# A change to a kernel

A Trainium2 kernel in Tile. Each change is traced through the code before it is run; then its result is given, and at the end why.

## The inputs

The reference program's inputs, by name, type and shape:

~~~text
L0_attn_x: float32 [2, 2048, 256]
L0_attn_ln_gamma: float32 [256]
L0_attn_ln_beta: float32 [256]
L0_attn_W_in: float32 [1024, 256]
L0_attn_conv_w: float32 [512, 1, 4]
L0_attn_conv_b: float32 [512]
L0_attn_W_out: float32 [256, 512]
L0_attn_A: float32 [16, 16]
L0_attn_Bm: float32 [16, 512]
L0_attn_Cm: float32 [16, 512]
L0_ffn_Wq: float32 [256, 512]
L0_ffn_bq: float32 [512]
L0_ffn_bn_gamma: float32 [64]
L0_ffn_bn_beta: float32 [64]
L0_ffn_sub_key0: float32 [32, 32]
L0_ffn_sub_key1: float32 [32, 32]
L0_ffn_expert_down: float32 [256, 256]
L0_ffn_expert_up: float32 [256, 256]
L1_attn_Wq: float32 [256, 256]
L1_attn_bq: float32 [256]
L1_attn_Wk: float32 [256, 256]
L1_attn_bk: float32 [256]
L1_attn_Wv: float32 [256, 256]
L1_attn_bv: float32 [256]
L1_attn_Wo: float32 [256, 256]
L1_attn_bo: float32 [256]
L1_ffn_gate_w: float32 [8, 256]
L1_ffn_gate_b: float32 [8]
L1_ffn_w1: float32 [8, 256, 1024]
L1_ffn_b1: float32 [8, 1024]
L1_ffn_w2: float32 [8, 1024, 256]
L1_ffn_b2: float32 [8, 256]
~~~

## The kernel

This version passes the check below. Parts that the changes do not touch are left out, as marked.

~~~python
from contextlib import ExitStack
import numpy as np
import concourse.bass as bass
import concourse.tile as tile
from concourse import mybir
from concourse._compat import with_exitstack
F32 = mybir.dt.float32
I32 = mybir.dt.int32
AF = mybir.ActivationFunctionType
ALU = mybir.AluOpType
AX = mybir.AxisListType
PSUM = bass.MemoryType.PSUM
DRAM = bass.MemoryType.DRAM
P = 128
B, L, D = 2, 2048, 256
T = B * L
NT = T // P
SW = 512
NST = T // SW
TPS = SW // P
SPB = L // SW
EPS = 1e-5
DI, DS, DC = 512, 16, 4
NI = DI // P
TAU = 4
NBLK = SW // TAU
PERIOD, SLOT = 68.0, 17.0
PLAN = dict(
    n2=-10, n2T=-5.5, v=-0.5, e=3, x0=2.5, c0=7, x1=10, c1=14, x2=17, c2=21,
    x3=22, c3=37, r0=9, r1=12.5, r2=16.5, r3=20, s=25, n1=8, n1T=13, z0=23,
    z1=32, z2=42, z3=48, y0=32, y1=38, y2=44, y3=50, rs=46, o0=59, o1=63.5,
    q0=31, q1=34, q2=41, q3=41, g0=51, g1=61, root0=50, root1=68, root2=85, root3=102,
    tile=57, turn=81, up=101.5, ls=145, xn1=151.5, bo=158, xn1T=156.5, gate=162, choose=171, count=185,
    place=193, sent0=198, sent1=205, sent2=206, sent3=212,
)
ZW = 2048
NPC = 2
PH, PQ, PK = 8, 64, 32
PE_N = 256
SENT = -5.0
GONE = -1e30
# ... lines 42 to 52 stand in the diff
def layers_kernel(
    ctx: ExitStack,
    tc: tile.TileContext,
    x: bass.AP,
    w_in: bass.AP,
    wx_nat: bass.AP,
    a_nat: bass.AP,
    a_tr: bass.AP,
    bm_tr: bass.AP,
    cm: bass.AP,
    w_out: bass.AP,
    wq0: bass.AP,
    key0: bass.AP,
    key1: bass.AP,
    e_down: bass.AP,
    e_up: bass.AP,
    w_rope: bass.AP,
    wv: bass.AP,
    bv: bass.AP,
    wo: bass.AP,
    bo: bass.AP,
    gate_w: bass.AP,
    gate_b: bass.AP,
    w1: bass.AP,
# ... lines 77 to 83 left out
):
    nc = tc.nc
    V, S, G, PE = nc.vector, nc.scalar, nc.gpsimd, nc.tensor
    keep = ctx.enter_context(tc.tile_pool(name="keep", bufs=1))
    dram = ctx.enter_context(tc.tile_pool(name="dram", bufs=1, space=DRAM))
# ... lines 89 to 92 left out
    pp = keep.tile([P, PP_N], F32, name="pp")
# ... lines 94 to 98 left out
    for st in range(NST):
        nc.sync.dma_start(xr[:, st * TPS:(st + 1) * TPS, :], x_t[:, st * TPS:(st + 1) * TPS, :])
        if st == 0:
            nc.sync.dma_start(pp, pp_in)
            nc.sync.dma_start(small, c_small)
    G.memset(nhalf, -0.5)
    ident = mats[:, M_ID, :]
    def col(c, n=1):
        return pp[:, c:c + n]
    buf = dram.tile([E * CAP, D], F32, name="buf")
    eout = dram.tile([E * CAP, D], F32, name="eout")
    def transposed(psum_pool, src, dc, tag="tp"):
        ps = psum_pool.tile([P, SW], F32, tag=tag, name="ps_tp")
        for k in range(TPS):
            PE.transpose(ps[:, k * P:(k + 1) * P], src[:, k, dc * P:(dc + 1) * P], ident)
        return ps
    with tc.tile_pool(name="xt", bufs=1) as xt:
        xnT1 = xt.tile([P, 2, T], F32, name="xnT1")
        with ExitStack() as c1:
            wp = c1.enter_context(tc.tile_pool(name="l0_w", bufs=1))
            w_in_sb = wp.tile([P, 2, 2 * DI], F32, name="w_in_sb")
            w_out_sb = wp.tile([P, NI, D], F32, name="w_out_sb")
            wq_sb = wp.tile([P, 2, PH * PQ], F32, name="wq_sb")
            down_sb = wp.tile([P, 2, PE_N], F32, name="down_sb")
            up_sb = wp.tile([P, 2, D], F32, name="up_sb")
            gate_sb = wp.tile([P, 2, E], F32, name="gate_sb")
            gb = wp.tile([P, E], F32, name="gb")
            bo_b = wp.tile([P, D], F32, name="bo_b")
            cpad = wp.tile([P, TAU, DI], F32, name="cpad")
            bw = wp.tile([P, 2, 32], F32, name="bw")
            lt = wp.tile([P, P], F32, name="lt")
            tt = wp.tile([DS, TAU, 32], F32, name="tt")
            pw = wp.tile([DS, 12, DS], F32, name="pw")
            dg = wp.tile([P, NPC, DC, P], F32, name="dg")
            kb = wp.tile([P, P], F32, name="kb")
            bn_a = wp.tile([P, 1], F32, name="bn_a")
            bn_b = wp.tile([P, NI], F32, name="bn_b")
            cnt = wp.tile([P, E], F32, name="cnt")
            s1 = wp.tile([P, NT], F32, name="s1")
            b1 = wp.tile([P, NT], F32, name="b1")
            s1p = wp.tile([P, NT], F32, name="s1p")
            s2 = wp.tile([P, NT], F32, name="s2")
            b2n = wp.tile([P, NT], F32, name="b2n")
            halo, carry = [], []
            for b in range(B):
                halo.append(wp.tile([P, NI, DC - 1], F32, name=f"halo{b}"))
                carry.append(wp.tile([DS, 1], F32, name=f"carry{b}"))
            with ExitStack() as c0:
                wk = c0.enter_context(tc.tile_pool(name="s_k", bufs=1))
                ps1 = c0.enter_context(tc.tile_pool(name="s_p1", bufs=1, space=PSUM))
                ps2 = c0.enter_context(tc.tile_pool(name="s_p2", bufs=2, space=PSUM))
# ... lines 150 to 167 left out
                nc.scalar.dma_start(gb, gate_b.partition_broadcast(P))
                nc.scalar.dma_start(bo_b, bo.partition_broadcast(P))
# ... lines 170 to 173 left out
                for b in range(B):
# ... lines 175 to 180 left out
                for i in range(2):
                    xg.append(wk.tile([P, TPS, D + 1], F32, name=f"xg{i}"))
# ... lines 183 to 186 left out
                def gather_rows(st):
                    ts = slice(st * TPS, (st + 1) * TPS)
# ... lines 189 to 195 left out
                    G.tensor_scalar(s1[:, ts], v, EPS, None, ALU.add)
                    G.tensor_tensor(s1[:, ts], s1[:, ts], h, ALU.pow)
                    V.scalar_tensor_tensor(b1[:, ts], m, -1.0, s1[:, ts], ALU.mult, ALU.mult)
                    for k in range(TPS):
                        t = st * TPS + k
                        S.activation(
                            xg[st % 2][:, k, 0:D], xr[:, t, :], AF.Identity, bias=b1[:, t:t + 1], scale=s1[:, t:t + 1]
                        )
                    r2 = wk.tile([P, TPS], F32, name="r2", bufs=2)
                    G.tensor_tensor(r2, v, s1[:, ts], ALU.mult)
                    G.tensor_tensor(r2, r2, s1[:, ts], ALU.mult)
                    G.tensor_scalar(r2, r2, EPS, None, ALU.add)
                    G.tensor_tensor(r2, r2, h, ALU.pow)
                    G.tensor_tensor(s2[:, ts], s1[:, ts], r2, ALU.mult)
                    G.tensor_tensor(b2n[:, ts], b1[:, ts], r2, ALU.mult)
                    G.tensor_scalar(s1p[:, ts], s1[:, ts], 1.0, None, ALU.add)
# ... lines 212 to 223 left out
                def powers():
# ... lines 225 to 228 left out
                    V.tensor_copy(id32[:, 0:DS], ident[:DS, :DS])
# ... lines 230 to 233 left out
                    for r, k in enumerate((2, 4, 6, 8)):
# ... lines 235 to 237 left out
                    V.tensor_copy(t4[:, 3, 0:DS], ident[:DS, :DS])
# ... lines 239 to 262 left out
                    for i in range(NPC):
                        for k in range(DC):
                            V.tensor_scalar(dg[:, i, k, :], ident, col(PP_CW + DC * i + k), None, ALU.mult)
                    yield
                todo = powers()
                for st in range(NST):
                    gather_rows(st)
                    for _ in range(2):
                        next(todo, None)
# ... lines 272 to 274 left out
                kt = wk.tile([P, P], F32, name="kt")
                k2 = wk.tile([P, 1], F32, name="k2")
                G.memset(kn, 0.0)
                for q, src in enumerate((key0, key1, key0, key1)):
                    nc.sync.dma_start(kn[q * PK:(q + 1) * PK, q * PK:(q + 1) * PK], src)
                V.tensor_tensor(kt, kn, kn, ALU.mult)
                V.tensor_reduce(k2, kt, AX.X, ALU.add)
                V.tensor_scalar(k2, k2, 1e-24, None, ALU.max)
                G.tensor_tensor(k2, k2, nhalf[:, 0:1], ALU.pow)
                V.tensor_scalar(kn, kn, k2, None, ALU.mult)
                ps = ps1.tile([P, SW], F32, tag="mm", name="ps_mm")
                PE.transpose(ps[:, :P], kn, ident)
                V.tensor_copy(kb, ps[:, :P])
                gm = wk.tile([P, 2, D + 1], F32, name="gm")
                V.tensor_scalar(gm[:, 0, :], psg, 1.0 / T, None, ALU.mult)
                V.tensor_scalar(gm[:, 1, P:], psh, 1.0 / T, None, ALU.mult)
                ps = ps1.tile([P, SW], F32, tag="mm", name="ps_mm")
                PE.transpose(ps[:, :P], gm[:, 0, P:D], ident)
                V.tensor_copy(gm[:, 1, 0:P], ps[:, :P])
                wgw = wk.tile([P, 2, PH * PQ], F32, name="wgw")
                for o in range(2):
# ... lines 296 to 300 left out
                    V.tensor_tensor(wgw[:, o, :], ps, wq_sb[:, o, :], ALU.mult)
                psm = ps1.tile([P, 2 * NI], F32, tag="st", name="ps_st")
                one = mats[:, M_ONE, 0:1]
                for m in range(NI):
                    ms = slice(m * P, (m + 1) * P)
                    for dc in range(2):
                        PE.matmul(
                            psm[:, m:m + 1], wq_sb[:, dc, ms], gm[:, dc, D:], start=(dc == 0), stop=(dc == 1)
                        )
                    for dc in range(2):
                        PE.matmul(
                            psm[:, NI + m:NI + m + 1], wgw[:, dc, ms], one, start=(dc == 0), stop=(dc == 1)
# ... lines 313 to 317 left out
                V.tensor_tensor(dev, mq[:, 0:NI], mq[:, 0:NI], ALU.mult)
                V.tensor_tensor(mq[:, NI:], mq[:, NI:], dev, ALU.subtract)
                V.tensor_scalar(mq[:, NI:], mq[:, NI:], 0.0, None, ALU.max)
                V.tensor_tensor(mq[:, 0:NI], mq[:, 0:NI], col(PP_BQ, NI), ALU.add)
                V.tensor_reduce(acc1[:, 0:1], mq[:, 0:NI], AX.X, ALU.add)
# ... lines 323 to 327 left out
                V.tensor_tensor(dev, dev, dev, ALU.mult)
                V.tensor_tensor(dev, dev, mq[:, NI:], ALU.add)
                V.tensor_reduce(acc1[:, 1:2], dev, AX.X, ALU.add)
# ... lines 331 to 334 left out
                V.tensor_tensor(bn_a, acc1[:, 2:3], col(PP_BNG), ALU.mult)
                V.tensor_scalar(bn_b, col(PP_BQ, NI), mean, bn_a, ALU.subtract, ALU.mult)
                V.tensor_scalar(bn_b, bn_b, col(PP_BNB), None, ALU.add)
            for n in range(E * CAP * D // (P * ZW)):
                nc.sync.dma_start(buf_z[n], zero)
            wk = c1.enter_context(tc.tile_pool(name="l0_k", bufs=1))
            ps1 = c1.enter_context(tc.tile_pool(name="l0_p1", bufs=1, space=PSUM))
            ps2 = c1.enter_context(tc.tile_pool(name="l0_p2", bufs=2, space=PSUM))
            NG16 = PH * 2
            sc2 = []
            for i in range(2):
                sc2.append(wk.tile([P, NG16, PK + 4], F32, name=f"sc{i}"))
# ... lines 347 to 349 left out
            def at(t, f, *args):
                plan.append((t, len(plan), f, args))
            def mamba(st, t0):
                b = st // SPB
                rows = xr[:, st * TPS:(st + 1) * TPS, :]
                h = {}
                def affine(dst, src, k, bias, scale):
                    t = st * TPS + k
                    S.activation(dst[:, k, :], src[:, k, :], AF.Identity, bias=bias[:, t:t + 1], scale=scale[:, t:t + 1])
                def rows_twice(k):
# ... lines 360 to 362 left out
                    affine(h["xn2"], rows, k, b2n, s2)
                def rows_twice_turned(dc):
                    h["tp"] = transposed(ps1, h["xn2"], dc)
                def rows_twice_taken(dc):
                    S.activation(
                        h["xn2T"][:, dc, :], h["tp"], AF.Identity, bias=col(PP_BETA + dc), scale=col(PP_GAMMA + dc)
                    )
                def rows_once(k):
# ... lines 371 to 373 left out
                    affine(h["xn"], rows, k, b1, s1)
                def rows_once_turned(dc):
                    h["tp"] = transposed(ps1, h["xn"], dc)
                def rows_once_taken(dc):
                    S.copy(xnTs[st][:, dc, :], h["tp"])
# ... lines 379 to 398 left out
                def x_part(m):
                    xp = h["xp", m] = wk.tile([P, DC - 1 + SW], F32, name="xp", bufs=2)
                    h["xps", m] = proj(m)
                    S.copy(xp[:, 0:DC - 1], halo[b][:, m, :])
                def x_taken(m):
                    xp = h["xp", m]
                    S.copy(xp[:, DC - 1:], h["xps", m])
                    S.copy(halo[b][:, m, :], xp[:, SW:])
# ... lines 407 to 411 left out
                def conv_pe_gate(m):
                    S.activation(h["xc"][:, m, :], h["cp", m], AF.Sigmoid, bias=col(PP_CB + m))
                def conv_pe_end(m):
                    xc = h["xc"][:, m, :]
                    V.scalar_tensor_tensor(xc, h["cp", m], col(PP_CB + m), xc, ALU.add, ALU.mult)
                def conv_dve(m, k):
                    w = PP_CW + DC * m
                    xp = h["xp", m]
                    if k == 0:
                        acc = h["acc", m] = wk.tile([P, SW], F32, name="acc", bufs=2)
                        V.tensor_scalar(acc, xp[:, DC - 1:], col(w + DC - 1), col(PP_CB + m), ALU.mult, ALU.add)
                    else:
                        acc = h["acc", m]
                        V.scalar_tensor_tensor(acc, xp[:, k - 1:k - 1 + SW], col(w + k - 1), acc, ALU.mult, ALU.add)
                def conv_dve_gate(m):
                    S.activation(h["xc"][:, m, :], h["acc", m], AF.Sigmoid)
                def conv_dve_end(m):
                    G.tensor_tensor(h["xc"][:, m, :], h["acc", m], h["xc"][:, m, :], ALU.mult)
# ... lines 430 to 450 left out
                def states():
                    hx = h["hx"]
                    ps = h["sm"] = ps1.tile([P, SW], F32, tag="sm", name="ps_s")
# ... lines 454 to 462 left out
                def z_gate(m):
                    h["sz", m] = wk.tile([P, SW], F32, name="sz", bufs=2)
                    S.activation(h["sz", m], h["zps", m], AF.Sigmoid)
# ... lines 466 to 473 left out
                def y_gate(m):
                    xc = h["xc"][:, m, :]
                    G.tensor_tensor(xc, xc, h["sz", m], ALU.mult)
                def rows_sum(k):
                    affine(rows, rows, k, b1, s1p)
                def out(n):
                    ps = h["o", n] = ps2.tile([P, 2, D], F32, tag="mm", name="ps_o")
                    for k in range(2):
                        c0 = (2 * n + k) * P
                        for m in range(NI):
                            PE.matmul(
                                ps[:, k, :], h["xc"][:, m, c0:c0 + P], w_out_sb[:, m, :],
                                start=(m == 0), stop=(m == NI - 1),
                            )
                def out_end(n):
                    V.tensor_tensor(rows[:, 2 * n:2 * n + 2, :], rows[:, 2 * n:2 * n + 2, :], h["o", n], ALU.add)
                def go(name, f, *args, add=0.0):
                    at(t0 + PLAN[name] + add, f, *args)
# ... lines 492 to 531 left out
            def experts(st, t0):
                tok = slice(st * SW, (st + 1) * SW)
                rows = xr[:, st * TPS:(st + 1) * TPS, :]
# ... lines 535 to 543 left out
                def queries_taken(m):
                    ps = h["qps", m]
                    h["sq", m] = wk.tile([P, SW], F32, name="sq", bufs=2)
                    S.activation(h["sq", m], ps, AF.Square, bias=bn_b[:, m:m + 1], scale=bn_a)
                    S.activation(h["qn"][:, m, :], ps, AF.Identity, bias=bn_b[:, m:m + 1], scale=bn_a)
                def norms(m):
                    if m == 0:
                        h["psn"] = ps1.tile([P, TPS, NG16], F32, tag="ms", name="ps_ms")
                    sq = h.pop(("sq", m))
# ... lines 553 to 569 left out
                def gelus_taken(ec):
                    S.activation(h["gl"][:, ec, :], h["gps", ec], AF.Gelu)
# ... lines 572 to 577 left out
                def cosines_end(k):
                    V.tensor_tensor(
# ... lines 580 to 582 left out
                        ALU.mult,
                    )
                def largest(k, n):
                    if n == 0:
                        h["m8"] = wk.tile([P, NG16, 8], F32, name="m8", bufs=2)
                    for g in range(4 * n, 4 * n + 4):
                        V.max(h["m8"][:, g, :], sc2[k % 2][:, g, 0:PK])
                    if n == 3:
                        V.memset(h["m8"][:, :, 4:8], SENT)
                def exponentials(k):
# ... lines 593 to 595 left out
                    S.activation(h["ex"], sc2[k % 2][:, :, 0:PK], AF.Exp)
                    S.activation(h["e8"], h["m8"][:, :, 0:4], AF.Exp)
# ... lines 598 to 603 left out
                def weights(k):
                    ex = h["ex"]
                    V.scalar_tensor_tensor(ex, h["mr"][:, :, 0:PK], GONE / 10, ex, ALU.is_lt, ALU.mult)
                    sums = wk.tile([P, NG16], F32, name="sums", bufs=2)
                    V.tensor_reduce(sums, h["e8"], AX.X, ALU.add)
# ... lines 609 to 613 left out
                    V.tensor_reduce(t1, e4[:, :, 0, 8:], AX.X, ALU.add)
                    V.tensor_tensor(t1, t1, r2[:, :, 0], ALU.mult)
                    V.tensor_reduce(h["tail"], t1, AX.X, ALU.add)
                    h["e0"] = wk.tile([P, PH, 8], F32, name="e0", bufs=2)
                    V.tensor_tensor(r2[:, :, 0], r2[:, :, 0], r2[:, :, 1], ALU.mult)
                    V.tensor_tensor(
                        h["e0"], e4[:, :, 0, 0:8], r2[:, :, 0].unsqueeze(2).to_broadcast([P, PH, 8]), ALU.mult
                    )
                def products(k, n):
                    hs = slice(n * PH // 2, (n + 1) * PH // 2)
                    prod = wk.tile([P, PH // 2, 8, PK], F32, name="prod", bufs=4)
                    V.tensor_tensor(
# ... lines 626 to 628 left out
                        ALU.mult,
# ... lines 630 to 636 left out
                def pairs_turned(k):
                    ps = h["pt", k] = ps2.tile([P, 2, P], F32, tag="q", name="ps_q")
                    for ec in range(2):
                        for n in range(2):
                            PE.matmul(
                                ps[:, ec, :], h["pf", k, 0][:, n, ec * P:(ec + 1) * P], ident,
                                start=(n == 0), stop=(n == 1),
                            )
                def pairs_end(k):
                    here = slice(k * P, (k + 1) * P)
                    if k % 2 == 0:
                        h["cT"] = wk.tile([P, 2, 2 * P], F32, name="cT", bufs=2)
                    V.tensor_tensor(h["cT"][:, :, (k % 2) * P:(k % 2 + 1) * P], h["pt", k], h["gl"][:, :, here], ALU.mult)
                def up(n):
                    ps = h["up", n] = ps2.tile([P, 2, D], F32, tag="q", name="ps_o")
                    for k in range(2):
                        for ec in range(2):
                            PE.matmul(
                                ps[:, k, :], h["cT"][:, ec, k * P:(k + 1) * P], up_sb[:, ec, :], start=(ec == 0), stop=(ec == 1)
                            )
                def up_end(n):
                    V.tensor_tensor(rows[:, 2 * n:2 * n + 2, :], rows[:, 2 * n:2 * n + 2, :], h["up", n], ALU.add)
# ... lines 659 to 661 left out
                    for k in range(2 * n, 2 * n + 2):
                        V.bn_stats(h["stats"][:, k, :], rows[:, k, :])
                        V.bn_aggr(h["lm"][:, k, :], h["stats"][:, k, :])
                def scales():
# ... lines 666 to 669 left out
                    G.tensor_tensor(ls[:, 1, :], lm[:, :, 0], ls[:, 0, :], ALU.mult)
                    G.tensor_scalar(ls[:, 1, :], ls[:, 1, :], -1.0, None, ALU.mult)
                def normalised(k):
# ... lines 673 to 675 left out
                    S.activation(
                        h["xn1"][:, k, :], rows[:, k, :], AF.Identity, bias=ls[:, 1, k:k + 1], scale=ls[:, 0, k:k + 1]
                    )
                def with_bias():
                    G.tensor_tensor(rows, rows, bo_b.unsqueeze(1).to_broadcast([P, TPS, D]), ALU.add)
                def normalised_turned(dc):
                    h["tp"] = transposed(ps1, h["xn1"], dc)
                def normalised_taken(dc):
                    S.copy(xnT1[:, dc, tok], h["tp"])
                def gates():
                    h["pg"] = ps1.tile([P, TPS, E], F32, tag="ms", name="ps_ms")
                    for k in range(TPS):
                        c0 = st * SW + k * P
                        for dc in range(2):
                            PE.matmul(
                                h["pg"][:, k, :], xnT1[:, dc, c0:c0 + P], gate_sb[:, dc, :],
# ... lines 692 to 697 left out
                def chosen():
# ... lines 699 to 703 left out
                    V.tensor_reduce(r1, lg, AX.X, ALU.max)
                    V.tensor_tensor(el, lg, over_e(r1), ALU.subtract)
                    V.tensor_tensor(oh, lg, over_e(r1), ALU.is_equal)
                    V.tensor_tensor(oh, oh, over_t(small[:, 0:E]), ALU.mult)
                    V.tensor_reduce(r1, oh, AX.X, ALU.max)
                    V.tensor_tensor(oh, oh, over_e(r1), ALU.is_equal)
                def chosen_exp():
                    S.activation(h["el"], h["el"], AF.Exp)
                def counted():
                    pc = h["pc"] = ps1.tile([P, 2, TPS, E], F32, tag="ms", name="ps_ms")
                    oh_f = h["oh"].rearrange("p k e -> p (k e)")
                    for n, m in enumerate((M_TRI, M_ONE)):
                        PE.matmul(pc[:, n].rearrange("p k e -> p (k e)"), mats[:, m, :], oh_f, start=True, stop=True)
                def placed(n):
                    pc, oh = h["pc"], h["oh"]
                    if n == 0:
                        tp = h["tp"] = wk.tile([P, TPS], F32, name="tp")
                        V.tensor_reduce(tp, h["el"], AX.X, ALU.add)
# ... lines 722 to 731 left out
                    V.tensor_tensor(kp, kp, oh, ALU.mult)
                    V.tensor_tensor(base, base, over_t(small[:, E:2 * E]), ALU.add)
                    V.tensor_tensor(base, base, kp, ALU.mult)
                    kept = wk.tile([P, TPS], F32, name="kept")
                    slot = wk.tile([P, TPS], F32, name="slot")
                    V.tensor_reduce(kept, kp, AX.X, ALU.add)
                    V.tensor_reduce(slot, base, AX.X, ALU.add)
                    ts = slice(st * TPS, (st + 1) * TPS)
                    V.tensor_tensor(gscale[:, ts], tp, kept, ALU.mult)
                    V.tensor_copy(slot_g[:, ts], slot)
                    V.tensor_scalar(kept, kept, -1e6, 1e6, ALU.mult, ALU.add)
# ... lines 743 to 750 left out
                def go(name, f, *args, add=0.0):
                    at(t0 + PLAN[name] + add, f, *args)
# ... lines 753 to 756 left out
                go("q3", norms_end, add=6)
# ... lines 758 to 760 left out
                for k in range(TPS):
# ... lines 762 to 765 left out
                    for n in range(4):
                        go("tile", largest, k, n, add=t + 0.8 + 0.7 * n)
# ... lines 768 to 776 left out
                    t = SLOT * 2 * n
                    go("up", up, n, add=t)
                    go("up", up_end, n, add=t + 2.5)
                go("ls", scales)
                for k in range(TPS):
                    go("xn1", normalised, k, add=0.5 * k)
                go("bo", with_bias)
                for dc in range(2):
                    go("xn1T", normalised_turned, dc, add=2 * dc)
                    go("xn1T", normalised_taken, dc, add=2 * dc + 1)
                go("gate", gates)
                go("choose", chosen)
                go("choose", chosen_exp, add=3)
                go("count", counted)
                go("place", placed, 0)
                go("place", placed, 1, add=3)
                for k in range(TPS):
                    go(f"sent{k}", sent, k)
            for st in range(NST):
                mamba(st, st * PERIOD)
                experts(st, st * PERIOD)
            ET = mybir.EngineType
            with tc.manual_schedule(engines={ET.PE, ET.DVE, ET.Activation, ET.Pool}):
                for t, n, f, args in sorted(plan, key=lambda p: p[:2]):
# ... lines 801 to 810 stand in the diff
            wo_sb = wp.tile([P, NG, D], F32, name="wo_sb")
            bv_b = wp.tile([P, D], F32, name="bv_b")
            nc.sync.dma_start(
# ... lines 814 to 855 stand in the diff
                if (i, o) == (0, 0):
                    rope["tab"] = wk.tile([P, 3, SW], F32, name="tab")
                    nc.sync.dma_start(rope["tab"], c_tab[c])
                tab = rope["tab"]
                ps = bank([P, SW])
                for dc in range(2):
                    PE.matmul(ps, wr_sb[:, dc, 2 * i + o, :], xnT1[:, dc, tok], start=(dc == 0), stop=(dc == 1))
                bias = col(PP_RB + 2 * i + o)
                both = ps.unsqueeze(1).to_broadcast([P, 2, SW])
                if o == 0:
                    rope["rot"] = wk.tile([P, 2, SW], F32, name="rot", bufs=2)
                    V.scalar_tensor_tensor(rope["rot"], both, bias, tab[:, 0:2, :], ALU.add, ALU.mult)
                else:
                    rot = rope["rot"]
                    t2 = wk.tile([P, 2, SW], F32, name="t2")
                    V.scalar_tensor_tensor(t2, both, bias, tab[:, 1:3, :], ALU.add, ALU.mult)
                    G.tensor_tensor(rot, rot, t2, ALU.subtract)
                    nc.sync.dma_start(qk_d[b, i].rearrange("z p l -> p z l")[:, :, here], rot)
            def fetch(u, c0, c1):
# ... lines 875 to 881 stand in the diff
            def values(b, g, c):
                ps = bank([P, TPS, P])
                for k in range(TPS):
                    c0 = b * L + c * SW + k * P
                    for dc in range(2):
                        PE.matmul(
                            ps[:, k, :], xnT1[:, dc, c0:c0 + P], wv_sb[:, dc, g * P:(g + 1) * P],
                            start=(dc == 0), stop=(dc == 1),
                        )
                va_h = va[b, g][:, :, 0:8 * (HD + 1)].rearrange("p k (h c) -> p k h c", c=HD + 1)
                V.tensor_tensor(
                    va_h[:, c * TPS:(c + 1) * TPS, :, 0:HD],
                    ps.rearrange("p k (h d) -> p k h d", d=HD),
                    bv_b[:, g * P:(g + 1) * P].rearrange("p (h d) -> p h d", d=HD)
                    .unsqueeze(1).to_broadcast([P, TPS, 8, HD]),
# ... lines 897 to 972 stand in the diff
            def divided(u, qb):
                b, g, z = units[u]
                if z == 0 and qb == 0:
                    ctx_sb[b, g] = wk.tile([P, NKT, 2, 4 * HD], F32, name="ctx_sb")
                a = av_sb.pop((u, qb))
                ps = bank([P, TPS, 4, 32])
                for k in range(TPS):
                    PE.transpose(ps[:, k].rearrange("p j r -> p (j r)"), a[:, k * P:(k + 1) * P], ident)
                rd = wk.tile([P, TPS, 4], F32, name="rd", bufs=2)
                V.reciprocal(rd, ps[:, :, :, HD])
                V.tensor_tensor(
                    ctx_sb[b, g][:, qb * TPS:(qb + 1) * TPS, z, :].rearrange("p k (j d) -> p k j d", d=HD),
                    ps[:, :, :, 0:HD],
                    rd.unsqueeze(3).to_broadcast([P, TPS, 4, HD]),
                    ALU.mult,
                )
            def turned(u, qb):
                b, g, z = units[u]
                ps = bank([P, SW])
                for k in range(TPS):
                    PE.transpose(
                        ps[:, k * P:(k + 1) * P],
                        ctx_sb[b, g][:, qb * TPS + k].rearrange("p z d -> p (z d)"), ident,
                    )
                cT[u, qb] = wk.tile([P, SW], F32, name="cT")
                S.copy(cT[u, qb], ps)
            def added(u, qb, h):
                b, g, z = units[u]
                t0 = b * NKT + qb * TPS + 2 * h
                ps = bank([P, 2, D])
                for k in range(2):
                    PE.matmul(
                        ps[:, k, :], cT[u, qb][:, (2 * h + k) * P:(2 * h + k + 1) * P], wo_sb[:, g, :],
                        start=True, stop=True,
                    )
                V.tensor_tensor(xr[:, t0:t0 + 2, :], xr[:, t0:t0 + 2, :], ps, ALU.add)
# ... lines 1009 to 1061 stand in the diff
        wp = c4.enter_context(tc.tile_pool(name="e_w", bufs=2))
        wk = c4.enter_context(tc.tile_pool(name="e_k", bufs=2))
        ps2 = c4.enter_context(tc.tile_pool(name="e_p", bufs=2, space=PSUM))
        HC = CAP // 2
        b2_b = wp.tile([P, E, D], F32, name="b2_b", bufs=1)
        nc.scalar.dma_start(b2_b.rearrange("p e d -> p (e d)"), b2.rearrange("e d -> (e d)").partition_broadcast(P))
        for e in range(E):
            xe = wk.tile([P, NC, D], F32, name="xe")
            nc.sync.dma_start(xe, buf[e * CAP:(e + 1) * CAP, :].rearrange("(c p) d -> p c d", p=P))
            w1_sb = wp.tile([P, 2, FF], F32, name="w1_sb")
            w2_sb = wp.tile([P, NF, D], F32, name="w2_sb")
            nc.sync.dma_start(w1_sb, w1[e].rearrange("(c p) f -> p c f", p=P))
            nc.sync.dma_start(w2_sb, w2[e].rearrange("(c p) d -> p c d", p=P))
            xeT = wk.tile([P, 2, CAP], F32, name="xeT")
            for dc in range(2):
                for c0, n in ((0, 4), (4, 1)):
                    ps = ps2.tile([P, SW], F32, tag="tp", name="ps_tp")
                    for k in range(n):
                        PE.transpose(ps[:, k * P:(k + 1) * P], xe[:, c0 + k, dc * P:(dc + 1) * P], ident)
                    V.tensor_copy(xeT[:, dc, c0 * P:(c0 + n) * P], ps[:, :n * P])
            hT = wk.tile([P, NF, CAP], F32, name="hT")
            for f in range(NF):
                ps = ps2.tile([P, 2, SW], F32, tag="h", name="ps_h")
                for hf in range(2):
                    for dc in range(2):
# ... lines 1087 to 1090 left out
                S.activation(
                    hT[:, f, :].rearrange("p (h n) -> p h n", h=2), ps[:, :, :HC], AF.Relu,
                    bias=col(PP_B1 + e * NF + f),
# ... lines 1094 to 1103 left out
        for t in range(NT):
# ... lines 1105 to 1109 left out
            V.scalar_tensor_tensor(xr[:, t, :], gt, gscale[:, t:t + 1], xr[:, t, :], ALU.mult, ALU.add)
            if t % TPS == TPS - 1:
                nc.sync.dma_start(out_t[:, t - TPS + 1:t + 1, :], xr[:, t - TPS + 1:t + 1, :])
def _constants():
    f = np.float32
    eye = np.eye(P, dtype=f)
    i = np.arange(P)
    mats = np.zeros((P, 6, P), f)
# ... lines 1118 to 1120 left out
    mats[:, M_MASK] = np.where(i[None, :] > i[:, None], f(MASKED), f(0.0))
    mats[:, M_AVG] = (i[:, None] % PQ == i[None, :] % PQ).astype(f) / f(2 * NI)
    mats[:, M_SEL, 0:4] = (i[:, None] // PK == np.arange(4)[None, :]).astype(f)
    small = np.zeros((P, 20), f)
    small[:, 0:E] = E - np.arange(E)
    small[:, E:2 * E] = CAP * np.arange(E)
    freq = np.power(f(10000.0), (f(-2.0) * np.arange(D // 2, dtype=f) / f(D)).astype(f)).astype(f)
    ang = np.arange(L, dtype=f)[:, None] * freq[None, :]
    tab = np.zeros((SPB, P, 3, SW), f)
    for n, fn in enumerate((np.cos, np.sin, np.cos)):
        tab[:, :, n, :] = fn(ang).astype(f).T.reshape(P, SPB, SW).transpose(1, 0, 2)
    return mats, small, tab
def _by_unit(a):
    a = a.reshape(a.shape[:-1] + (2, NG, 4 * HD))
    return np.swapaxes(a, -3, -2).reshape(a.shape[:-3] + (D,))
def _layout(i):
    f = np.float32
    mats, small, tab = _constants()
    pp = np.zeros((P, PP_N), f)
    pp[:, PP_GAMMA:PP_GAMMA + 2] = i["L0_attn_ln_gamma"].reshape(2, P).T
    pp[:, PP_BETA:PP_BETA + 2] = i["L0_attn_ln_beta"].reshape(2, P).T
    pp[:, PP_CW:PP_CW + NI * DC] = i["L0_attn_conv_w"].reshape(NI, P, DC).transpose(1, 0, 2).reshape(P, NI * DC)
    pp[:, PP_CB:PP_CB + NI] = i["L0_attn_conv_b"].reshape(NI, P).T
    pp[:, PP_BQ:PP_BQ + NI] = i["L0_ffn_bq"].reshape(NI, P).T
    pp[:, PP_BNG] = np.tile(i["L0_ffn_bn_gamma"], 2)
    pp[:, PP_BNB] = np.tile(i["L0_ffn_bn_beta"], 2)
    rope_w, n = [], 0
    for name, w, b in (("q", "L1_attn_Wq", "L1_attn_bq"), ("k", "L1_attn_Wk", "L1_attn_bk")):
        for o in range(2):
# ... lines 1150 to 1157 stand in the diff
        w_in=i["L0_attn_W_in"].T,
        wx_nat=i["L0_attn_W_in"][:DI],
        a_nat=i["L0_attn_A"],
        a_tr=i["L0_attn_A"].T,
        bm_tr=i["L0_attn_Bm"].T,
        cm=i["L0_attn_Cm"],
        w_out=i["L0_attn_W_out"].T,
        wq0=i["L0_ffn_Wq"],
        key0=i["L0_ffn_sub_key0"],
        key1=i["L0_ffn_sub_key1"],
        e_down=i["L0_ffn_expert_down"].T,
        e_up=i["L0_ffn_expert_up"],
        w_rope=np.concatenate(rope_w, axis=1),
        wv=_by_unit(i["L1_attn_Wv"]),
        bv=_by_unit(i["L1_attn_bv"]),
        wo=_by_unit(i["L1_attn_Wo"].T).T,
        bo=i["L1_attn_bo"],
        gate_w=i["L1_ffn_gate_w"].T,
        gate_b=i["L1_ffn_gate_b"],
        w1=i["L1_ffn_w1"],
        w2=i["L1_ffn_w2"],
        b2=i["L1_ffn_b2"],
        pp_in=pp,
        c_mats=mats,
# ... lines 1182 to 1184 left out
def kernel(**inputs):
# ... lines 1186 to 1188 left out
    arrays, args = {}, {}
    for name, a in _layout({k: np.asarray(v) for k, v in inputs.items()}).items():
        a = np.ascontiguousarray(a)
        arrays[f"in_{name}"] = a
        args[name] = nc.dram_tensor(f"in_{name}", a.shape, mybir.dt.from_np(a.dtype), kind="ExternalInput").ap()
    args["out"] = nc.dram_tensor("out_x", (B, L, D), F32, kind="ExternalOutput").ap()
    with tile.TileContext(nc) as tc:
        layers_kernel(tc, **args)
    r = run_bass_kernel_spmd(nc, [arrays], core_ids=[0])
    return r.results[0]["out_x"]
~~~

## The check

Each version is built for the chip and then run in the instruction-level simulator with its race detector on. The run must end, and the outputs must be finite and agree with the reference within bounds. A version can fail by a data race, a semaphore race, a deadlock, NaN or inf, wrong values, a read of memory that it has not written, or a refusal by the build. The simulator fills memory that was never written with NaN and refuses most reads of bytes that still belong to an earlier tile. Tile gives a tile its slot at its first write; tiles of one tag take their slots in the order in which the code first writes them, while other ready work may be reordered; a deadlock over slots is found when the kernel is built.

## Change 1, to the kernel above

~~~diff
--- before.py
+++ after.py
@@ -42,11 +42,11 @@
 AH, HD = 16, 16
 NG = 2
 MASKED = -1e30
-LEAD = 19
+LEAD = 20
 E, FF, CAP = 8, 1024, 640
 NF = FF // P
 NC = CAP // P
-PP_GAMMA, PP_BETA, PP_CW, PP_CB, PP_BQ, PP_BNG, PP_BNB, PP_RB, PP_QROW, PP_KROW, PP_B1 = 0, 2, 4, 20, 24, 28, 29, 30, 34, 35, 36
+PP_GAMMA, PP_BETA, PP_CW, PP_CB, PP_BQ, PP_BNG, PP_BNB, PP_RB, PP_QROW, PP_B1 = 0, 2, 4, 20, 24, 28, 29, 30, 34, 38
 PP_N = PP_B1 + E * NF
 M_ID, M_TRI, M_ONE, M_MASK, M_AVG, M_SEL = range(6)
 @with_exitstack
@@ -801,10 +801,8 @@
                     f(*args)
         with ExitStack() as c3:
             wp = c3.enter_context(tc.tile_pool(name="a_w", bufs=1))
-            qk = c3.enter_context(tc.tile_pool(name="a_qk", bufs=3))
             wk = c3.enter_context(tc.tile_pool(name="a_k", bufs=1))
-            ps_s = c3.enter_context(tc.tile_pool(name="a_s", bufs=2, space=PSUM))
-            ps_m = c3.enter_context(tc.tile_pool(name="a_m", bufs=3, space=PSUM))
+            ps_m = c3.enter_context(tc.tile_pool(name="a_m", bufs=7, space=PSUM))
             ps1 = c3.enter_context(tc.tile_pool(name="a_1", bufs=1, space=PSUM))
             wr_sb = wp.tile([P, 2, 4, P], F32, name="wr_sb")
             wv_sb = wp.tile([P, 2, D], F32, name="wv_sb")
@@ -814,42 +812,44 @@
                 wr_sb.rearrange("p c k m -> p c (k m)"), w_rope.rearrange("(c p) m -> p c m", p=P)
             )
             nc.sync.dma_start(wv_sb, wv.rearrange("(c p) m -> p c m", p=P))
+            nc.sync.dma_start(bv_b, bv.partition_broadcast(P))
             nc.sync.dma_start(wo_sb, wo.rearrange("(g p) m -> p g m", p=P))
-            nc.sync.dma_start(bv_b, bv.partition_broadcast(P))
             NKT = L // P
             VW = 8 * (HD + 1) + 15
-            mpads = []
-            for i in range(2):
-                mpads.append(wp.tile([P, TPS, P], F32, name=f"mpad{i}"))
-                G.memset(mpads[i], 0.0)
+            units = [(b, g, z) for b in range(B) for g in range(NG) for z in range(2)]
+            NU = len(units)
+            scores_of = [(qb, kt) for qb in range(SPB) for kt in range(TPS * (qb + 1))]
+            SPU = len(scores_of)
+            n_all = NU * SPU
+            largest_of = [None] * SPU
+            for qb, n in enumerate((1, 17, 21, 29)):
+                for r in range(TPS - 1):
+                    largest_of[n + r] = (TPS * qb + TPS - 2 - r, qb)
+            rest = iter(
+                [(TPS * qb + r, kc) for qb in range(SPB) for r in range(TPS) for kc in range(qb + (r == TPS - 1))]
+            )
+            largest_of = [c or next(rest) for c in largest_of]
+            qT, kT, mx, left, av, pt = {}, {}, {}, {}, {}, {}
+            av_sb, ctx_sb, cT, rope = {}, {}, {}, {}
+            def bank(shape):
+                return ps_m.tile(shape, F32, tag="p1", name="ps_p1")
+            qk_d = dram.tile([B, 2, 2, P, L], F32, name="qk_d")
+            held = [[wp.tile([P, L], F32, name=f"{rows}{n}") for rows in ("qT", "kT")] for n in range(3)]
+            def prepared(n):
+                G.memset(held[n][0], 0.0)
+                G.memset(held[n][1], 1.0)
+            def cleared(u):
+                G.memset(held[u % 3][0], 0.0)
+            prepared(0)
+            mpads = [wp.tile([P, P], F32, name=f"mpad{i}") for i in range(2)]
+            for m in mpads:
+                G.memset(m, 0.0)
             mask_w = wp.tile([P, SW], F32, name="mask_w")
             G.memset(mask_w, 0.0)
             G.tensor_copy(mask_w[:, SW - P:], mats[:, M_MASK, :])
-            units = [(b, g, z) for b in range(B) for g in range(NG) for z in range(2)]
-            largest_of = [
-                (u, qt, kc) for u in range(len(units)) for qt in range(NKT) for kc in range(qt // TPS + 1)
-            ]
-            scores_of = [
-                (u, qb, kt) for u in range(len(units)) for qb in range(SPB) for kt in range(TPS * (qb + 1))
-            ]
-            SPU = len(scores_of) // len(units)
-            qT, kT, va, mx, av, pt = {}, {}, {}, {}, {}, {}
-            ctx_sb, av_sb, cT = {}, {}, {}
-            def bank(shape):
-                return ps_m.tile(shape, F32, tag="p1", name="ps_p1")
-            qk_d = dram.tile([B, 2, 2, P, L], F32, name="qk_d")
-            held = [[], []]
-            for n in range(3):
-                for i, (rows, row) in enumerate((("qT", None), ("kT", PP_KROW))):
-                    t = qk.tile([P, L], F32, name=f"{rows}{n}", bufs=1)
-                    G.memset(t, 0.0)
-                    if row is not None:
-                        V.tensor_scalar(t, t, col(row), None, ALU.add)
-                    held[i].append(t)
-            def begin_unit(b, g):
-                va[b, g] = qk.tile([P, NKT, VW], F32, tag="va", name="va", bufs=2)
-                G.memset(va[b, g], 1.0)
-            rope = {}
+            vas = [wp.tile([P, NKT, VW], F32, name=f"va{i}") for i in range(2)]
+            G.memset(vas[0], 1.0)
+            va = {(b, g): vas[(b * NG + g) % 2] for b in range(B) for g in range(NG)}
             def project(b, c, i, o):
                 here = slice(c * SW, (c + 1) * SW)
                 tok = slice(b * L + c * SW, b * L + (c + 1) * SW)
@@ -875,7 +875,7 @@
                 b, g, z = units[u]
                 here = slice(c0 * SW, c1 * SW)
                 for i, d in enumerate((qT, kT)):
-                    d[u] = held[i][u % 3]
+                    d[u] = held[u % 3][i]
                     for j in range(4):
                         r = (4 * g + j) * HD
                         nc.sync.dma_start(d[u][32 * j:32 * j + HD, here], qk_d[b, i, z, r:r + HD, here])
@@ -897,76 +897,68 @@
                     ALU.add,
                 )
             def largest(n, j):
-                u, qt, kc = largest_of[n]
+                u, (qt, kc) = n // SPU, largest_of[n % SPU]
                 nk = qt // TPS + 1
                 if (u, qt) not in mx:
-                    mx[u, qt] = wk.tile([P, 4, SPB], F32, name="mx", bufs=3)
+                    mx[u, qt] = wk.tile([P, 4, SPB], F32, name="mx", bufs=12)
+                    left[u, qt] = 4 * nk
                 w = SW if kc < nk - 1 else (qt % TPS + 1) * P
                 r = slice(32 * j, 32 * j + 32)
                 ps = bank([P, SW])
                 PE.matmul(
                     ps[:, :w], qT[u][r, qt * P:(qt + 1) * P], kT[u][r, kc * SW:kc * SW + w], start=True, stop=True
                 )
-                return ps, w
-            def reduced(n, j, ps, w):
-                u, qt, kc = largest_of[n]
                 to = mx[u, qt][:, j, kc:kc + 1]
-                if kc == qt // TPS:
+                if kc == nk - 1:
                     V.tensor_tensor_reduce(
                         out=ps[:, :w], in0=ps[:, :w], in1=mask_w[:, SW - w:], scale=1.0, scalar=2 * MASKED,
                         op0=ALU.add, op1=ALU.max, accum_out=to,
                     )
                 else:
                     V.tensor_reduce(to, ps[:, :w], AX.X, ALU.max)
-            def row_done(n):
-                u, qt, kc = largest_of[n]
-                if kc == qt // TPS:
-                    m = mpads[(u * SPB + qt // TPS) % 2]
-                    V.tensor_reduce(
-                        m[:, qt % TPS].rearrange("p (j r) -> p j r", r=32)[:, :, HD],
-                        mx.pop((u, qt))[:, :, :kc + 1], AX.X, ALU.max, negate=True,
-                    )
+                left[u, qt] -= 1
+                if not left[u, qt]:
+                    m = mpads[(u * SPB + qt // TPS) % 2].rearrange("p (j r) -> p j r", r=32)
+                    V.tensor_reduce(m[:, :, HD + qt % TPS], mx.pop((u, qt))[:, :, :nk], AX.X, ALU.max, negate=True)
             def into_queries(u, qb):
-                m = mpads[(u * SPB + qb) % 2]
                 ps = bank([P, SW])
+                PE.transpose(ps[:, 0:P], mpads[(u * SPB + qb) % 2], ident)
                 for k in range(TPS):
-                    PE.transpose(ps[:, k * P:(k + 1) * P], m[:, k, :], ident)
-                here = slice(qb * SW, (qb + 1) * SW)
-                V.scalar_tensor_tensor(qT[u][:, here], qT[u][:, here], col(PP_QROW), ps, ALU.mult, ALU.add)
-            def scores(n, jj):
-                u, qb, kt = scores_of[n]
+                    c0 = qb * SW + k * P
+                    to = qT[u][:, c0:c0 + P]
+                    V.scalar_tensor_tensor(to, ps[:, 0:P], col(PP_QROW + k), to, ALU.mult, ALU.add)
+            def scores(n, j):
+                u, (qb, kt) = n // SPU, scores_of[n % SPU]
                 c0 = max(0, kt - TPS * qb) * P
-                ps = ps_s.tile([P, 2, SW], F32, tag="s", name="ps_s")
-                for i in range(2):
-                    r = slice(32 * (2 * jj + i), 32 * (2 * jj + i) + 32)
-                    PE.matmul(
-                        ps[:, i, c0:], kT[u][r, kt * P:(kt + 1) * P], qT[u][r, qb * SW + c0:(qb + 1) * SW],
-                        start=True, stop=True,
-                    )
-                return ps
-            def exps(n, jj, ps):
-                u, qb, kt = scores_of[n]
-                c0 = max(0, kt - TPS * qb) * P
-                p = pt[n, jj] = wk.tile([P, 2, SW], F32, name="pt", bufs=4)
-                S.activation(p[:, :, c0:], ps[:, :, c0:], AF.Exp, scale=HD ** -0.5)
+                ps = bank([P, SW])
+                r = slice(32 * j, 32 * j + 32)
+                PE.matmul(
+                    ps[:, c0:], kT[u][r, kt * P:(kt + 1) * P], qT[u][r, qb * SW + c0:(qb + 1) * SW],
+                    start=True, stop=True,
+                )
+                p = pt[n, j] = wk.tile([P, SW], F32, name="pt", bufs=8)
+                S.activation(p[:, c0:], ps[:, c0:], AF.Exp, scale=HD ** -0.5)
                 if kt >= TPS * qb:
                     G.affine_select(
-                        out=p[:, :, c0:c0 + P], in_=p[:, :, c0:c0 + P], pattern=[[0, 2], [1, P]],
+                        out=p[:, c0:c0 + P], in_=p[:, c0:c0 + P], pattern=[[1, P]],
                         compare_op=ALU.is_ge, fill=0.0, base=0, channel_multiplier=-1,
                     )
-            def weighted(n):
-                u, qb, kt = scores_of[n]
+            def weighted(n, half):
+                u, (qb, kt) = n // SPU, scores_of[n % SPU]
                 b, g, z = units[u]
-                c0 = max(0, kt - TPS * qb) * P
-                if kt == 0:
+                lo = max(half * SW // 2, (kt - TPS * qb) * P)
+                hi = (half + 1) * SW // 2
+                if kt == half == 0:
                     av[u, qb] = ps1.tile([P, SW], F32, tag="av", name="ps_av")
                 for j in range(4):
                     v0 = (4 * z + j) * (HD + 1)
-                    PE.matmul(
-                        av[u, qb][32 * j:32 * j + 32, c0:], va[b, g][:, kt, v0:v0 + 32], pt[n, j // 2][:, j % 2, c0:],
-                        start=(kt == 0), stop=(kt == TPS * (qb + 1) - 1),
-                    )
-                del pt[n, 0], pt[n, 1]
+                    if lo < hi:
+                        PE.matmul(
+                            av[u, qb][32 * j:32 * j + 32, lo:hi], va[b, g][:, kt, v0:v0 + 32], pt[n, j][:, lo:hi],
+                            start=(kt == half == 0), stop=(kt == TPS * qb + 2 * half + 1), skip_group_check=True,
+                        )
+                    if half:
+                        del pt[n, j]
             def taken(u, qb):
                 av_sb[u, qb] = wk.tile([P, SW], F32, name="av_sb", bufs=2)
                 S.copy(av_sb[u, qb], av.pop((u, qb)))
@@ -1009,53 +1001,51 @@
             more = {}
             def after(step, f, *args):
                 more.setdefault(step, []).append((f, args))
-            n_all = len(scores_of)
-            for b in range(B):
+            first = -LEAD - 1
+            for c, step in enumerate((first, first + 1, first + 5, first + 15)):
+                for i in range(2):
+                    for o in range(2):
+                        after(step, project, 0, c, i, o)
+                after(step, fetch, 0, c, c + 1)
+                after(step + 2, values, 0, 0, c)
+            for n in (1, 2):
+                after(first + 6 + 2 * n, prepared, n)
+            after(first + 12, G.memset, vas[1], 1.0)
+            n = iter((3, 7, 12, 16, 22, 26, 28, 31, 38, 42, 46, 54, 58, 63, 72, 93))
+            for c in range(SPB):
+                for i in range(2):
+                    for o in range(2):
+                        after(next(n), project, 1, c, i, o)
+            for u in range(NU):
+                n0 = u * SPU
+                if u >= 3:
+                    after(n0 - 2 * SPU + 9, cleared, u)
+                if u:
+                    after(max(n0 - SPU - LEAD + 16, 0) if u < 3 else n0 - 2 * SPU + 10, fetch, u, 0, SPB)
+                for qb in range(SPB):
+                    end = n0 + TPS * (qb + 1) * (qb + 2) // 2
+                    after(n0 + (-16, 2, 4, 22)[qb], into_queries, u, qb)
+                    after(end, taken, u, qb)
+                    after(n0 + (8, 15, 29, 41)[qb], divided, u, qb)
+                    if units[u][2] == 1:
+                        after(n0 + (10, 21, 33, 42)[qb], turned, u, qb)
+                        after(n0 + (11, 23, 36, 43)[qb], added, u, qb, 0)
+                        after(n0 + (13, 25, 37, 48)[qb], added, u, qb, 1)
+            for k in range(1, B * NG):
                 for c in range(SPB):
-                    parts = [(project, b, c, i, o) for i in range(2) for o in range(2)]
-                    if b == 0:
-                        step = -LEAD + (0, 2, 6, 14)[c]
-                        for f, *args in parts + [(fetch, 0, c, c + 1)]:
-                            after(step - 1, f, *args)
-                    else:
-                        for m, (f, *args) in enumerate(parts):
-                            after(16 + 24 * c + 6 * m, f, *args)
-            for u in range(1, len(units)):
-                after(max((u - 1) * SPU - LEAD + 16, 0), fetch, u, 0, SPB)
-            for k, (b, g) in enumerate([(b, g) for b in range(B) for g in range(NG)]):
-                more.setdefault(2 * SPU * k - SPU + 1 if k else -LEAD - 1, []).append((begin_unit, (b, g)))
-                for c in range(SPB):
-                    after(2 * SPU * k - SPU + 6 + 8 * c if k else -LEAD + (0, 2, 6, 14)[c] - 1, values, b, g, c)
-            n = 0
-            for u in range(len(units)):
-                for qb in range(SPB):
-                    n += TPS * (qb + 1)
-                    after(n - LEAD, into_queries, u, qb)
-                    after(n, taken, u, qb)
-                    after(n + 1, divided, u, qb)
-                    if units[u][2] == 1:
-                        after(n + 3, turned, u, qb)
-                        after(n + 5, added, u, qb, 0)
-                        after(n + 6, added, u, qb, 1)
-            with tc.manual_schedule(engines={mybir.EngineType.PE}):
-                for f, args in more.pop(-LEAD - 1):
-                    f(*args)
-                for n in range(-LEAD, n_all + 8):
-                    s, q = 0 <= n < n_all, n + LEAD < n_all
-                    for jj in range(2):
-                        ps = scores(n, jj) if s and jj == 0 else None
-                        ms = [(j, *largest(n + LEAD, j)) for j in (2 - 2 * jj, 3 - 2 * jj)] if q else []
-                        if s and jj == 1:
-                            ps = scores(n, jj)
-                        for j, p, w in ms:
-                            reduced(n + LEAD, j, p, w)
-                        if s:
-                            exps(n, jj, ps)
-                        if jj == 0 and 0 < n <= n_all:
-                            weighted(n - 1)
-                    if q:
-                        row_done(n + LEAD)
-                    for f, args in more.pop(n, ()):
+                    after((k - 1) * 2 * SPU + (21, 22, 42, 62)[c], values, k // NG, k % NG, c)
+            ET = mybir.EngineType
+            with tc.manual_schedule(engines={ET.PE, ET.DVE, ET.Activation, ET.Pool}):
+                for n in range(first, n_all + 10):
+                    for what in ("s3", "q0", "s1", "q2", "w0", "s2", "q1", "s0", "q3", "w1"):
+                        j = int(what[1])
+                        if what[0] == "s" and 0 <= n < n_all:
+                            scores(n, j)
+                        if what[0] == "q" and 0 <= n + LEAD < n_all:
+                            largest(n + LEAD, j)
+                        if what[0] == "w" and 0 < n <= n_all:
+                            weighted(n - 1, j)
+                    for f, args in sorted(more.pop(n, ()), key=lambda m: m[0] is not taken):
                         f(*args)
                 assert not more and not pt and not av
     with ExitStack() as c4:
@@ -1150,8 +1140,8 @@
             rope_w.append(i[w][:, o::2])
             pp[:, PP_RB + n] = i[b][o::2]
             n += 1
-    pp[:, PP_QROW] = np.arange(P) % 32 != HD
-    pp[:, PP_KROW] = np.arange(P) % 32 == HD
+    for k in range(TPS):
+        pp[:, PP_QROW + k] = np.arange(P) % 32 == HD + k
     pp[:, PP_B1:] = i["L1_ffn_b1"].reshape(E, NF, P).transpose(2, 0, 1).reshape(P, E * NF)
     return dict(
         x=i["L0_attn_x"],
~~~

### Trace

1. Hunks in order.
   - Constants: `LEAD` 19 to 20; `PP_KROW` goes, `PP_QROW` spans columns 34..37, `PP_B1` becomes 38.
   - Pools: `a_qk` and `a_s` go; `a_m` has 7 banks and `a_1` has 1.
   - Setup: the `bv_b` load moves; `largest_of` is permuted; `held`, `mpads`, `vas` live in `wp`; `prepared` and `cleared` are new.
   - `fetch`: indexes `held[u % 3][i]`.
   - `largest` absorbs `reduced` and `row_done`; `mx` has 12 buffers; `left` counts.
   - `into_queries`: one transpose and four adds. `scores` takes one head per bank; `pt` has 8 buffers. `weighted` works in halves.
   - The schedule is rewritten with hand-set step numbers, and four engines are manually ordered.
   - `_layout` fills four QROW columns.

2. Columns: PP_RB 30..33, QROW 34..37, B1 from 38. `for k in range(TPS)` writes 34..37, and `pp[:, PP_B1:]` starts after them. No overlap.

3. PSUM: `a_m` has one tag of 7 banks, each tile 2 KiB or less; `a_1` has one. That makes 8 of 8. In SBUF, `pt` was 4 x 4 KiB and is 8 x 2 KiB; the six `held` tiles stay 8 KiB each; `mpads` shrinks. Growth is small, so no sum is needed.

4. Does the permuted order cover every pair? SPU = 4+8+12+16 = 40.
   - Fixed entries: 1..3 = (2,0),(1,0),(0,0); 17..19 = (6,1),(5,1),(4,1); 21..23 = (10,2),(9,2),(8,2); 29..31 = (14,3),(13,3),(12,3).
   - `rest` yields 1+5+9+13 = 28 entries; with the 12 fixed ones that is 40.
   - Index i runs at step n0+i-20. Block qb 0 ends at index 3 (n0-17), qb 1 at 19 (n0-1), qb 2 at 23 (n0+3), qb 3 at 39 (n0+19).
   - `into_queries` runs at n0-16, +2, +4, +22, after each of these, and before the scores at n0, +4, +12, +24. The maxima precede every use.

5. Could two query blocks mix in `mpads`? Buffer 0: qb 2 first writes at index 20 (step n0), while qb 0 was consumed at n0-16. Buffer 1: qb 1 first finishes a tile at index 8 (n0-12), while qb 3 of the previous unit was consumed at n0-18. qb 3 starts finishing tiles at index 31 (n0+11), after n0+2. The next unit's qb 0 starts at n0+20, after n0+4. The columns stay apart.

6. The max row: the transpose puts tile k's negated maxima on partitions 32j+16+k; `col(PP_QROW + k)` selects that row for tile k's columns. kT rows 16..31 of each group are 1 by `G.memset(held[n][1], 1.0)`, and qT rows there are 0 until the add. The product is q.k minus max. For reuse, `cleared(u)` runs at n0-71 while unit u-3's last score is at n0-81. The row is zero again before `fetch` at n0-70. Each `scalar_tensor_tensor` has one PSUM tensor and one SBUF tensor, which is legal for VectorE.

7. `mx`: tiles are first written in the order 3,2,1,0,4,5,6,7,8,... The 13th, tile 12 at index 24, takes the slot of tile 3, finished at index 0. Tile 8 is live from 9 to 23, well within 12 slots. `left` starts at 4*nk and each call subtracts one, so every column up to nk is written before the reduction.

8. `weighted`: both halves share a bank and quadrants. Only kt = 0, half 0 has `start`. The Trainium skill's PSUM page says a first_mm matmul clears the whole bank on its quadrants and a later one without it overwrites where the bit is clear. Half 1 at kt 0 is such a later one, after half 0 on the same engine: "w0" precedes "w1". It overwrites, then accumulates. Diagonal kt = 4qb+2 gives lo = 256 = hi for half 0, which is skipped, and its stop was at 4qb+1. `pt` is deleted under half 1 after both reads. `taken` is sorted first at step `end`, before the next `av` tile at end+1.

9. `va`: `vas[1]` is set at step -9 and its values start at 21. `vas[0]` is refilled for k = 2 from step 101, after unit 1's last read at step 80. k = 3 starts at 181, after 160. The columns of ones are untouched by `values`, since it writes `0:HD` only.

10. The tail: `divided`, `turned` and `added` offsets rise in order for each qb; cT is read by +11 and +13, +23 and +25, +36 and +37, +43 and +48 before each next `turned`. The last step is 280+48 = 328, and the loop reaches n_all+9 = 329. The assertion holds.

11. First fetches: `first` = -21. The projections and fetches of batch 0 stand at -21, -20, -16, -6, each `fetch` registered after its four `project` calls. Tile 4 is needed at index 4 (-16), tile 8 at index 9 (-11), tile 12 at index 24 (4). All are loaded earlier. `prepared(1)` at -13 and `prepared(2)` at -11 precede fetches at 0 and 36.

12. Batch 1: is everything in `qk_d[1]` written before unit 4 fetches it? The iterator has 16 entries, consumed as c, i, o:
    - c = 0: 3, 7, 12, 16; c = 1: 22, 26, 28, 31; c = 2: 38, 42, 46, 54; c = 3: 58, 63, 72, 93.
    - `project` stores only in the `o` = 1 branch, by `nc.sync.dma_start(qk_d[b, i]...[:, :, here], rot)`. So `qk_d[1, 1]`, columns 1536..2047 (the keys of chunk 3), is stored at step 93.
    - Unit 4 is (1, 0, 0), with n0 = 160. Since u >= 3, its fetch is at `n0 - 2 * SPU + 10` = 160-80+10 = 90, with range 0..SPB, all four chunks.
    - Step 90 is issued in code before step 93.

13. Could a dependency repair it? Tile orders accesses by the traced sequence: the fetch is traced first, so the later store waits for the read. Nothing holds the read back for a store not yet traced. Sorting inside `more` acts only within one step. `qk_d` is one DRAM tile with no initialising write and no second use of its bytes, and the batch 1 range is distinct from batch 0. No second fetch exists for unit 4: each u above 0 has exactly one `after(..., fetch, u, 0, SPB)`.

14. Check on neighbours: unit 3 is batch 0 and fetches at step 50, fine. Unit 5 fetches at 200-80+10 = 130, after 93, fine. For the query side of unit 4, `qk_d[1, 0]` chunk 3 is stored at 63, fine. Only the key chunk is missing. It would be consumed from index 31 of unit 4, at step 171-20 = 151, by `largest`, which reads `kT[4]` columns 1536 and up. The old formula with the new constants, 160-40-20+16 = 116, would have come after 93; the changed distance for u >= 3 is what crosses it.

15. Weighing: steps 2 to 11 close. Step 12 is certain on every schedule: unit 4's fetch reads 512 columns of `qk_d[1, 1]` that no instruction has written. It is ordered by the tracked write-after-read, so it is not a race. The bytes hold the simulator's NaN fill, so if the DMA itself were let through, NaN would reach the scores, which makes E the second choice. The forecast is a read of never-written DRAM.

Verdict before the run: it reads memory that it has not written, or goes out of bounds (chance of passing: 4 in 100).

### Result

The version produced NaN or inf.

~~~text
NonfiniteError: qk_d_5876 has 8192 nan elements, 25%
~~~

## Trying a fix

Step 12 found this fault. Each `fetch` DMA reads 16 x 2048 = 32768 elements of `qk_d`; unit 4's keys lack one chunk, 16 x 512 = 8192, the reported 25%. The last `project` must precede step 90, so its 93 becomes 88.

~~~diff
--- before.py
+++ after.py
@@ -1012,5 +1012,5 @@
                 after(first + 6 + 2 * n, prepared, n)
             after(first + 12, G.memset, vas[1], 1.0)
-            n = iter((3, 7, 12, 16, 22, 26, 28, 31, 38, 42, 46, 54, 58, 63, 72, 93))
+            n = iter((3, 7, 12, 16, 22, 26, 28, 31, 38, 42, 46, 54, 58, 63, 72, 88))
             for c in range(SPB):
                 for i in range(2):
~~~

The store of the last key chunk is now traced at step 88 and unit 4's fetch at 90, so Tile makes the read wait for it. The count of projections is still 16, their order is unchanged, and no tile or space is added. `rot` and `tab` keep their sequence. Later fetches, at 130 and after, were already behind the stores. The remaining risk is a second fault in the units after the stop. Chance of passing: 93 in 100.

The patched version passed the check.

The run confirms that the order was the fault; the patched version was not run on a chip. The patch cures it, as the store is now traced before the load. It gives up five steps of spacing before the last `project`. Moving unit 4's fetch past step 93 would also mend it.

"Each `fetch` DMA reads 16 x 2048" is false for unit 0, whose calls load 512 columns each. "must precede step 90" is too strict: at 90 the `project` call, registered first, would still run before the fetch.

## Why change 1 failed

The deciding rule is the traced order described in step 13, together with the check's stated NaN fill. Before the change, batch 1's last projection stood at 16 + 24 * 3 + 6 * 3 = 106 and unit 4's fetch at 3 * 40 - 19 + 16 = 117, so the store came first.

A chip would be harmed too, by the code's own order: the load would bring in whatever DRAM held, and unit 4 has no second fetch (not run).

The trace in hindsight. The cause was found, but the kind of failure was missed: step 15 forecast "a read of never-written DRAM" as the reported fault and put NaN second, while the message reports NaN. Step 12 decided it.

Step 14 is false in "from index 31 of unit 4, at step 171-20 = 151". Chunk 3 of the keys is first used by (14,3) at index 29, so the step is 160 + 29 - 20 = 169; even index 31 gives 171, as `LEAD` was subtracted twice.

The trace named no second fault, and the patched version's pass supports the closures in steps 2 to 11 for the simulator.

To carry over. When a hand-numbered schedule moves a load from a DRAM scratch tile earlier, or a store to it later, compute the step of every store that feeds the load, the last entry of any uneven step list above all. Tile then keeps the traced order, even when the load is traced before its store.
